# A change to a kernel

A Trainium2 kernel in Tile. Each change is traced through the code before it is run; then its result is given, and at the end why.

## The inputs

From the reference program:

~~~python
kernel_name = 'mk_recurrent_d1_jaxref_r4_6749d9'
~~~

The reference program's inputs, by name, type and shape:

~~~text
L0_attn_x: float32 [8, 512, 512]
L0_attn_Wq: float32 [512, 512]
L0_attn_bq: float32 [512]
L0_attn_Wk: float32 [512, 512]
L0_attn_bk: float32 [512]
L0_attn_Wv: float32 [512, 512]
L0_attn_bv: float32 [512]
L0_attn_Wo: float32 [512, 512]
L0_attn_bo: float32 [512]
L0_ffn_SU_ug: float32 [512]
L0_ffn_SU_dp: float32 [2048]
L0_ffn_Wscale_ug: float32 [4096]
L0_ffn_Wscale_dp: float32 [512]
L0_ffn_W_up: float32 [2048, 512]
L0_ffn_W_gate: float32 [2048, 512]
L0_ffn_W_down: float32 [512, 2048]
~~~

## The kernel

This version passes the check below.

~~~python
from contextlib import ExitStack, contextmanager
import concourse.bass as bass
import concourse.tile as tile
from concourse import mybir
from concourse.masks import make_identity
from concourse._compat import with_exitstack
F32 = mybir.dt.float32
AF = mybir.ActivationFunctionType
ALU = mybir.AluOpType
PSUM = bass.MemoryType.PSUM
DRAM = bass.MemoryType.DRAM
P1, P2, P7, P3, P4, P5, P6 = range(7)
@with_exitstack
def kernel_body(
    ctx: ExitStack,
    tc: tile.TileContext,
    x: bass.AP,
    wq_t: bass.AP,
    wk_t: bass.AP,
    wv_t: bass.AP,
    wo_t: bass.AP,
    wup_t: bass.AP,
    wgate_t: bass.AP,
    wdown_t: bass.AP,
    cols: bass.AP,
    bo: bass.AP,
    wscale_dp: bass.AP,
    out: bass.AP,
):
    nc = tc.nc
    P = 128
    B, L, D = x.shape
    FF = wup_t.shape[1]
    KD = D // P
    NT = L // P
    NF = FF // P
    NG = NF // 2
    NU = NG // 2
    H = L // 2
    EPS = 1e-5
    QSCALE = 32 ** -0.5
    const = ctx.enter_context(tc.tile_pool(name="const", bufs=1))
    xop = ctx.enter_context(tc.tile_pool(name="xop", bufs=1))
    hop = ctx.enter_context(tc.tile_pool(name="hop", bufs=2))
    wpool = ctx.enter_context(tc.tile_pool(name="wpool", bufs=4))
    xin = ctx.enter_context(tc.tile_pool(name="xin", bufs=1))
    t8 = ctx.enter_context(tc.tile_pool(name="t8", bufs=6))
    snap = ctx.enter_context(tc.tile_pool(name="snap", bufs=6))
    small = ctx.enter_context(tc.tile_pool(name="small", bufs=2))
    ps = ctx.enter_context(tc.tile_pool(name="ps", bufs=2, space=PSUM))
    dram = ctx.enter_context(tc.tile_pool(name="dram", bufs=1, space=DRAM))
    @contextmanager
    def background(behind=150):
        at = tc.cur_priority
        tc.cur_priority = at + behind
        yield
        tc.cur_priority = at
    urgent, idle = [], []
    def later(us, fn, *args, soon=False):
        (urgent if soon else idle).append((us, fn, args))
    def pace(ins, us):
        while us > 0 and (urgent or idle):
            t, fn, args = (urgent or idle).pop(0)
            with tc.issue_after(ins.ins):
                fn(*args)
            us -= t
    def catch_up():
        while urgent or idle:
            _, fn, args = (urgent or idle).pop(0)
            fn(*args)
    cols_sb = const.tile([P, cols.shape[1]], F32, tag="cols", name="cols_sb")
    offs = {}
    at = 0
    for name, n in (
        ("bq", KD), ("bk", KD), ("bv", KD), ("su_ug", KD),
        ("su_dp", NF), ("w_up", NF), ("w_gate", NF),
    ):
        offs[name] = at
        at += n
    def col(name, i, n=1):
        return cols_sb[:, offs[name] + i : offs[name] + i + n]
    bo_r = const.tile([P, D], F32, tag="bo_r", name="bo_r")
    ident = const.tile([P, P], F32, tag="ident", name="ident")
    had = const.tile([P, P], F32, tag="had", name="had")
    ones = const.tile([P, 1], F32, tag="ones", name="ones")
    su_ug = const.tile([P, KD], F32, tag="su_ug", name="su_ug")
    su_dp = const.tile([P, NF], F32, tag="su_dp", name="su_dp")
    def load_x(b, t=None, parts=1):
        if t is None:
            t = xin.tile([P, 3, 7, P], F32, tag="x", name=f"x_{b}")
            t = t.rearrange("p c s e -> p (c s e)")[:, : NT * D].rearrange("p (n d) -> p n d", n=NT)
        n = NT // parts
        for i in range(0, NT, n):
            nc.sync.dma_start(
                t[:, i : i + n], x[b, i * P : (i + n) * P, :].rearrange("(n p) d -> p n d", p=P)
            )
        return t
    def layernorm(b, xt, parts=1):
        n = NT // parts
        for i in range(0, NT, n):
            mv = small.tile([P, n, 2], F32, tag="mv", name=f"mv_{b}_{i}")
            for t in range(n):
                st = small.tile([P, 6], F32, tag="st", name=f"st_{b}_{i}_{t}")
                nc.vector.bn_stats(st, xt[:, i + t, :])
                nc.vector.bn_aggr(mv[:, t, :], st)
            rstd = small.tile([P, n], F32, tag="rstd", name=f"rstd_{b}_{i}")
            nc.vector.tensor_scalar(rstd, mv[:, :, 1], EPS, None, ALU.add)
            nc.scalar.activation(rstd, rstd, AF.Sqrt)
            nc.vector.reciprocal(rstd, rstd)
            for t in range(n):
                nc.vector.tensor_scalar(
                    xt[:, i + t, :], xt[:, i + t, :], mv[:, t, 0:1], rstd[:, t : t + 1],
                    ALU.subtract, ALU.mult,
                )
    def first_layernorms(xs):
        mv, rs = (
            snap.tile([P, L], F32, tag="s", name=n)[:, : 4 * NT].rearrange("p (t i) -> p t i", i=2)
            for n in ("mv_first", "rs_first")
        )
        then = []
        def pinned(ins):
            tc.keep_in_program_order(ins)
        for i in range(2 * NT + 1):
            if i < 2 * NT:
                x, r = xs[i // NT][:, i % NT, :], rs[:, i, 0:1]
                st = small.tile([P, 6], F32, tag="st", name=f"st_first_{i}")
                pinned(nc.vector.bn_stats(st, x))
                pinned(nc.vector.bn_aggr(mv[:, i, :], st))
                pinned(nc.vector.tensor_scalar(r, mv[:, i, 1:2], EPS, None, ALU.add))
                nc.scalar.activation(r, r, AF.Sqrt)
            if i:
                x, m, r = xs[(i - 1) // NT][:, (i - 1) % NT, :], mv[:, i - 1, 0:1], rs[:, i - 1, 0:1]
                n = rs[:, i - 1, 1:2]
                pinned(nc.vector.reciprocal(r, r))
                if i <= NT:
                    pinned(nc.vector.scalar_tensor_tensor(n, m, -1.0, r, ALU.mult, ALU.mult))
                    nc.scalar.activation(x, x, AF.Identity, bias=n, scale=r)
                else:
                    pinned(nc.vector.tensor_scalar(x, x, m, r, ALU.subtract, ALU.mult))
    def normalized(b):
        xt = load_x(b)
        d = dram.tile([L, D], F32, tag=f"d_x_{b}", name=f"d_x_{b}")
        kept[f"x_{b}"] = d
        def store():
            nc.sync.dma_start(d.rearrange("(n p) d -> p n d", p=P), xt)
        if b > 3:
            layernorm(b, xt)
            store()
            return
        mv = small.tile([P, NT, 2], F32, tag="mv", name=f"mv_{b}")
        rstd = small.tile([P, NT], F32, tag="rstd", name=f"rstd_{b}")
        def stats(t):
            st = small.tile([P, 6], F32, tag="st", name=f"st_{b}_{t}")
            nc.vector.bn_stats(st, xt[:, t, :])
            nc.vector.bn_aggr(mv[:, t, :], st)
        def root():
            nc.vector.tensor_scalar(rstd, mv[:, :, 1], EPS, None, ALU.add)
            nc.scalar.activation(rstd, rstd, AF.Sqrt)
        def scaled(t):
            if t == 0:
                nc.vector.reciprocal(rstd, rstd)
            nc.vector.tensor_scalar(
                xt[:, t, :], xt[:, t, :], mv[:, t, 0:1], rstd[:, t : t + 1], ALU.subtract, ALU.mult
            )
        def start():
            for t in range(NT):
                later(0.8, stats, t)
            later(0.3, root)
            for t in range(NT):
                later(0.6, scaled, t)
            later(0.0, store)
        at(12, start)
    def squares(b):
        if b % 2:
            z = t8.tile([P, KD, L], F32, tag="t", name=f"z_{b}")
        else:
            z = xin.tile([P, 3, 7, P], F32, tag="x", name=f"z_{b}")
            z = z.rearrange("p c s e -> p (c s e)")[:, : KD * L].rearrange("p (c t) -> p c t", c=KD)
        d = kept[f"x_{b}"].rearrange("(i t) (c j f) -> j t c i f", t=32, j=4, f=32)
        for j in range(4):
            nc.sync.dma_start(z[32 * j : 32 * j + 32].rearrange("p c (i f) -> p c i f", f=32), d[j])
        return z
    def next_tokens(b, xo):
        za, z = squares(b), squares(b + 1)
        def turned(place, z, h):
            for j in range(2):
                later(0.7, nc.vector.transpose, xo[:, place, j : j + 3 : 2, :], z[:, 2 * h + j])
        def less(o, a, b):
            later(1.2, nc.vector.tensor_tensor, xo[:, o, 0:4], xo[:, a, 0:4], xo[:, b, 0:4], ALU.subtract)
        turned(P1, za, 0)
        turned(P2, za, 1)
        def rest():
            turned(P7, z, 0)
            turned(P3, z, 1)
            less(P5, P7, P1)
            less(P6, P3, P5)
            less(P7, P3, P7)
            less(P4, P2, P6)
        at(10, rest)
    def transposed(b, xt, xo):
        s = b % 2
        for t in range(NT):
            pt = ps.tile([P, KD, P], F32, tag="t", name=f"pt_{b}_{t}")
            for c in range(KD):
                nc.tensor.transpose(pt[:, c, :], xt[:, t, c * P : (c + 1) * P], ident)
            q = 2 * (t // 2)
            o = xo[:, :, q : q + 2, t % 2 * P : t % 2 * P + P]
            if s == 0:
                nc.scalar.copy(o[:, P1 : P2 + 1], pt.rearrange("p (h j) t -> p h j t", h=2))
            else:
                b12, b22 = pt[:, 0:2], pt[:, 2:4]
                nc.scalar.copy(o[:, P3], b22)
                nc.vector.tensor_tensor(o[:, P5], b12, o[:, P1], ALU.subtract)
                nc.vector.tensor_tensor(o[:, P6], b22, o[:, P5], ALU.subtract)
                nc.vector.tensor_tensor(o[:, P7], o[:, P3], b12, ALU.subtract)
        if s == 1:
            o = xo[:, :, 0:4]
            nc.vector.tensor_tensor(o[:, P4], o[:, P2], o[:, P6], ALU.subtract)
    def inner_tokens(xo):
        for o, a, b in ((P5, P7, P1), (P6, P3, P5), (P4, P2, P6)):
            later(2.0, nc.vector.tensor_tensor, xo[:, :, o], xo[:, :, a], xo[:, :, b], ALU.subtract)
    def inner_t3(xo, factors):
        for i in factors:
            nc.vector.tensor_tensor(xo[:, i, P7], xo[:, i, P3], xo[:, i, P7], ALU.subtract)
    def encode_tokens(eng, o):
        eng.tensor_tensor(o[..., P5, :], o[..., P7, :], o[..., P1, :], ALU.subtract)
        eng.tensor_tensor(o[..., P6, :], o[..., P3, :], o[..., P5, :], ALU.subtract)
        eng.tensor_tensor(o[..., P4, :], o[..., P2, :], o[..., P6, :], ALU.subtract)
        eng.tensor_tensor(o[..., P7, :], o[..., P3, :], o[..., P7, :], ALU.subtract)
    def encode_weights(eng, w):
        w = w.rearrange("p j s e -> p s j e") if len(w.shape) == 4 else w
        eng.tensor_tensor(w[:, P5], w[:, P7], w[:, P4], ALU.add)
        eng.tensor_tensor(w[:, P6], w[:, P5], w[:, P1], ALU.subtract)
        eng.tensor_tensor(w[:, P3], w[:, P2], w[:, P6], ALU.subtract)
        eng.tensor_tensor(w[:, P7], w[:, P1], w[:, P7], ALU.subtract)
    kept = {}
    inner = {}
    def new_w(name):
        return wpool.tile([P, 2, 7, P], F32, tag="w", name=f"w_{name}")
    def keep_w(name, w):
        d = dram.tile([P, 2 * 7 * P], F32, tag=f"d_{name}", name=f"d_{name}")
        nc.sync.dma_start(d, w.rearrange("p j s e -> p (j s e)"))
        kept[name] = d
        return w
    def stream_w(name):
        w = new_w("%s_%s" % (name[0], name[1] if type(name[1]) is int else "%d_%d" % name[1]))
        if name[0] == "gu":
            u, i = name[1]
            nc.sync.dma_start(w, inner[u][:, i])
        elif name[0] == "down":
            h, i = name[1]
            while wd_made[h] < 4:
                assert urgent or idle
                _, fn, args = (urgent or idle).pop(0)
                fn(*args)
            w = by_factor(w, 4)
            nc.sync.dma_start(w, wd[h][:, i])
        else:
            nc.sync.dma_start(flat(w), kept["%s_%d" % name])
            if name[0] == "o":
                w = by_factor(w)
        return w
    def raw_w(name, src, n0, dn, step, c0, dc):
        w = new_w(name)
        for a in range(2):
            tiles = src[:, c0 + a * dc : c0 + a * dc + P].rearrange("(n p) e -> p n e", p=P)
            for b in range(2):
                n = n0 + b * dn
                place = (P1, P2, P7, P4)[2 * a + b]
                nc.sync.dma_start(w[:, :, place, :], tiles[:, n : n + step + 1 : step])
        return w
    def flat(w):
        return w.rearrange("p j s e -> p (j s e)")
    def by_factor(w, n=1):
        w = flat(w) if len(w.shape) == 4 else w
        w = w[:, : 7 * n * 2 * P] if n == 1 else w[:, : n * 2 * P]
        return w.rearrange("p (s e) -> p s e", e=2 * P)
    def rows_w(w, src, n0, dn):
        for a in range(2):
            for b in range(2):
                n = n0 + b * dn
                nc.sync.dma_start(
                    w[:, (P1, P2, P7, P4)[2 * a + b]], src[n * P : (n + 1) * P, a * 2 * P : (a + 1) * 2 * P]
                )
    wd_made = [0, 0]
    wd = [dram.tile([P, 7, 4, 2 * P], F32, tag=f"d_down_{h}", name=f"d_down_{h}") for h in range(2)]
    def down_w(u, j):
        t = t8.tile([P, 2, 7, P], F32, tag="t", name=f"wd_{u}_{j}")
        w = by_factor(t)
        rows_w(w, wd_f, u + NU * j, NG)
        def encode():
            for o, a, b, op in (
                (P5, P7, P4, ALU.add), (P6, P5, P1, ALU.subtract), (P3, P2, P6, ALU.subtract), (P7, P1, P7, ALU.subtract)
            ):
                later(0.5, nc.vector.tensor_tensor, w[:, o], w[:, a], w[:, b], op)
            later(0.0, store)
        def store():
            nc.sync.dma_start(wd[u // 2][:, :, 2 * (u % 2) + j], w)
            wd_made[u // 2] += 1
        at(8, encode)
    def inner_w(m, u, w0, w1):
        if u not in inner:
            inner[u] = dram.tile([P, 7, 2, 7, P], F32, tag=f"d_gu_{u}", name=f"d_gu_{u}")
        d = inner[u][:, :, ("gate", "up").index(m)]
        def store(c, t):
            nc.sync.dma_start(d[:, :, c, :], t)
        store(P1, w0[:, 0])
        store(P2, w0[:, 1])
        store(P4, w1[:, 1])
        t = xin.tile([P, 3, 7, P], F32, tag="x", name=f"s_{m}_{u}")
        def made(c, i, a, b, op):
            nc.vector.tensor_tensor(t[:, i], a, b, op)
            store(c, t[:, i])
        later(1.0, made, P5, 0, w1[:, 0], w1[:, 1], ALU.add, soon=True)
        later(1.0, made, P6, 1, t[:, 0], w0[:, 0], ALU.subtract, soon=True)
        later(1.0, made, P3, 2, w0[:, 1], t[:, 1], ALU.subtract, soon=True)
        later(1.0, made, P7, 0, w0[:, 0], w1[:, 0], ALU.subtract, soon=True)
    agenda = []
    now = [0, 0]
    def at(place, fn):
        agenda.append((now[0] + place, now[1], fn))
        now[1] += 1
    def advance(n):
        end = now[0] + n
        while agenda and min(agenda)[0] < end:
            step = min(agenda, key=lambda e: e[:2])
            agenda.remove(step)
            now[0] = max(now[0], step[0])
            step[2]()
        now[0] = end
    def drain():
        advance(max([0] + [e[0] + 1 - now[0] for e in agenda]))
    def bank(tag, name, n):
        return ps.tile([P, n, L // n], F32, tag=tag, bufs={"px": 3, "py": 1, "pz": 2, "t": 2}[tag], name=f"{tag}_{name}")
    def group(name, ws, rhs, dst, then, bias=(None, None)):
        n = len(ws)
        u = n
        def product(p, i, first):
            for k in range(n):
                r = rhs(k, i)
                nc.tensor.matmul(
                    p.rearrange("p a t -> p (a t)") if len(r.shape) == 2 else p, ws[k][:, i, :], r,
                    start=(first and k == 0), stop=(k == n - 1), skip_group_check=True,
                )
        def snapshot(what, i):
            s = snap.tile([P, L], F32, tag="s", name=f"{what}_{name}")
            b = bias[min(i, 1)]
            p = px.rearrange("p a t -> p (a t)")
            if b is None:
                nc.scalar.copy(s, p)
            else:
                nc.scalar.activation(s, p, AF.Identity, bias=b)
            return s
        def output(i, s, p):
            pace(nc.vector.tensor_tensor(dst[i], s, p.rearrange("p a t -> p (a t)"), ALU.add), 1.7)
        px, py, pz = (bank(t, name, 2) for t in ("px", "py", "pz"))
        sums = {}
        def p1():
            product(px, P1, True)
            sums["a"] = snapshot("sa", 0)
        def p2():
            product(py, P2, True)
            output(0, sums["a"], py)
        def p6():
            product(px, P6, False)
            sums["b"] = snapshot("sb", 1)
        def p7():
            product(pz, P7, True)
        def p5():
            product(px, P5, False)
            sums["c"] = snapshot("sc", 2)
            output(2, sums["c"], pz)
        def p3():
            product(px, P3, False)
        def p4():
            product(pz, P4, False)
            output(1, sums["b"], pz)
            then(px.rearrange("p a t -> p (a t)"))
        at(0, p1)
        at(u, p2)
        at(3 * u, p6)
        at(5 * u, p7)
        at(6 * u, p5)
        at(9 * u, p3)
        at(11 * u, p4)
        advance(7 * u)
        between()
    def token_groups(name, n, tok, wts, dst, add=None, early=None, done=None, last=None):
        px, py, pz = {}, {}, {}
        sums, ws = {}, {}
        def product(p, i, g, first, ks=None, cs=range(2)):
            if i not in ws:
                ws[i] = wts(i)
            for k in ks or range(n):
                t = tok(k, i)
                for c in cs:
                    nc.tensor.matmul(
                        p[:, c], t[:, (2 * g + c) * P : (2 * g + c + 1) * P], ws[i](k),
                        start=(first and k == 0 and c == cs[0]), stop=(k == n - 1), skip_group_check=True,
                    )
        def read(what, o, a, s, g):
            if o is None:
                o = snap.tile([P, 2, 2 * P], F32, tag="s", name=f"{what}_{name}_{g}")
            if add is None:
                nc.scalar.copy(o, px[g])
            else:
                pace(nc.vector.tensor_tensor(o, px[g], add(a, s, g), ALU.add), 1.3)
            return o
        def output(o, p, a, s, g):
            pace(nc.vector.tensor_tensor(dst(a, s, g), o, p, ALU.add), 1.0)
            if done:
                done(a, s, g)
        def p1(g, ks=None):
            if g not in px:
                px[g] = bank("px", f"{name}_{g}", 2)
            product(px[g], P1, g, True, ks)
            if ks is None or n - 1 in ks:
                sums["a", g] = read("sa", None, 0, 0, g)
        def p7(g, ks=None):
            if g not in pz:
                pz[g] = bank("pz", f"{name}_{g}", 2)
            if g == 1 and last:
                if "t" not in pz:
                    pz["t"] = bank("t", name, 2)
                product(pz[g], P7, g, True, ks, cs=(0,))
                product(pz["t"], P7, g, True, ks, cs=(1,))
            else:
                product(pz[g], P7, g, True, ks)
        def p2(g):
            py[g] = bank("py", f"{name}_{g}", 2)
            product(py[g], P2, g, True)
            output(sums["a", g], py[g], 0, 0, g)
        def p6(g):
            product(px[g], P6, g, False)
            sums["b", g] = read("sb", None, 1, 0, g)
        def p5(g):
            product(px[g], P5, g, False)
            s = read("sc", None, 1, 1, g)
            if g == 0 or not last:
                output(s, pz[g], 1, 1, g)
                return
            for c in range(2):
                nc.vector.tensor_tensor(dst(1, 1, g)[:, c], s[:, c], pz[g if c == 0 else "t"][:, c], ALU.add)
            done(1, 1, g)
        def p3(g):
            product(px[g], P3, g, False)
            read("", dst(0, 1, g), 0, 1, g)
            if done:
                done(0, 1, g)
        def p4(g):
            if g == 0 or not last:
                product(pz[g], P4, g, False)
                output(sums["b", g], pz[g], 1, 0, g)
                return
            for c in range(2):
                p = pz[g if c == 0 else "t"]
                product(p, P4, g, False, cs=(c,))
                nc.vector.tensor_tensor(dst(1, 0, g)[:, c], sums["b", g][:, c], p[:, c], ALU.add)
                last(c)
        steps = [(p, g) for p in (p1, p7) for g in range(2)]
        place = 0
        if early:
            a, b = range(early), range(early, n)
            for p, g in steps:
                at(place, lambda p=p, g=g: p(g, a))
                place += early
            place = max([place] + [e[0] - now[0] for e in agenda])
            for p, g in steps:
                at(place, lambda p=p, g=g: p(g, b))
                place += n - early
            steps = []
        steps += [(p2, 0), (p6, 0), (p2, 1), (p6, 1)]
        steps += [(p, g) for p in (p5, p3, p4) for g in range(2)]
        for p, g in steps:
            at(place, lambda p=p, g=g: p(g))
            place += n
        advance(place)
        between()
    def block_product(name, w, x, out, add, done):
        px, py, pz = (bank(t, name, 2) for t in ("px", "py", "pz"))
        sums = {}
        def product(p, i, first):
            for lane in range(2):
                nc.tensor.matmul(
                    p[:, lane], w[:, lane, i, :], x[:, i, :],
                    start=(first and lane == 0), stop=True, skip_group_check=True,
                )
        def read(what, m, q):
            s = snap.tile([P, 2, H], F32, tag="s", name=f"{what}_{name}")
            if add is None:
                nc.scalar.copy(s, px)
            else:
                nc.vector.tensor_tensor(s, px, add[:, m, :, q], ALU.add)
            return s
        def p1():
            product(px, P1, True)
            sums["a"] = read("sa", 0, 0)
        def p2():
            product(py, P2, True)
            nc.vector.tensor_tensor(out[:, 0, :, 0], sums["a"], py, ALU.add)
        def p7():
            product(pz, P7, True)
        def p6():
            product(px, P6, False)
            sums["b"] = read("sb", 1, 0)
        def p5():
            product(px, P5, False)
            sums["c"] = read("sc", 1, 1)
            nc.vector.tensor_tensor(out[:, 1, :, 1], sums["c"], pz, ALU.add)
        def p3():
            product(px, P3, False)
            if add is None:
                nc.scalar.copy(out[:, 0, :, 1], px)
            else:
                nc.vector.tensor_tensor(out[:, 0, :, 1], px, add[:, 0, :, 1], ALU.add)
        def p4():
            product(pz, P4, False)
            nc.vector.tensor_tensor(out[:, 1, :, 0], sums["b"], pz, ALU.add)
            if done:
                done()
        for place, fn in ((0, p1), (2, p2), (3, p7), (4, p6), (8, p5), (12, p3), (13, p4)):
            at(place, fn)
        advance(7)
    def x_rhs(xo):
        return lambda k, i: xo[:, i, k : k + 3 : 2, :]
    def attention(p, xo, co, get_w):
        def project(m, g, then):
            w = get_w(m, g)
            r = t8.tile([P, 2, 2, L], F32, tag="t", name=f"{m}_{p}_{g}")
            b = (col("b" + m, g), col("b" + m, g + 2))
            def whole(px):
                nc.scalar.activation(r[:, 0, 1], px, AF.Identity, bias=b[0])
                then(r)
            group(
                f"{m}_{p}_{g}", [w[:, 0], w[:, 1]], x_rhs(xo),
                (r[:, 0, 0], r[:, 1, 0], r[:, 1, 1]), whole, b,
            )
        def elu_plus_one(r, name):
            neg = t8.tile([P, 2, 2, L], F32, tag="t", name=f"neg_{name}")
            for h in range(2):
                nc.scalar.activation(neg[:, h], r[:, h], AF.Relu, scale=-1.0)
                nc.scalar.activation(neg[:, h], neg[:, h], AF.Exp, scale=-1.0)
                nc.vector.scalar_tensor_tensor(r[:, h], r[:, h], 1.0, neg[:, h], ALU.add, ALU.max)
        def heads(g):
            phi = {}
            def with_k(k):
                phi["k"] = k
                elu_plus_one(k, f"k_{p}_{g}")
            def with_v(v):
                k = phi["k"]
                for h in range(2):
                    nc.gpsimd.tensor_tensor(v[:, h], v[:, h], k[:, h], ALU.mult)
                at(4, lambda: sums(k, v))
            def sums(k, v):
                for h in range(2):
                    for s in range(2):
                        nc.vector.tensor_tensor_scan(
                            k[:, h, s], ones.to_broadcast([P, L]), v[:, h, s], 0.0, ALU.mult, ALU.add
                        )
            def with_q(q):
                k = phi["k"]
                elu_plus_one(q, f"q_{p}_{g}")
                for h in range(2):
                    nc.vector.scalar_tensor_tensor(
                        co[:, g, h : h + 3 : 2, :], k[:, h], QSCALE, q[:, h], ALU.mult, ALU.mult
                    )
                encode_tokens(nc.gpsimd, co[:, g])
            project("k", g, with_k)
            project("v", g, with_v)
            project("q", g, with_q)
        for g in range(2):
            heads(g)
    def put_by(name, t):
        d = dram.tile([P, NT * D], F32, tag=f"d_{name}", name=f"d_{name}")
        nc.sync.dma_start(d, t.rearrange("p n d -> p (n d)"))
        kept[name] = d
    def fetch(name):
        t = t8.tile([P, NT, D], F32, tag="t", name=name)
        nc.sync.dma_start(t.rearrange("p n d -> p (n d)"), kept[name])
        return t
    def block(t, a, g):
        return t[:, 2 * g : 2 * g + 2, a * 2 * P : (a + 1) * 2 * P]
    def project_out(p, co, get_w):
        ws = [get_w("o", k) for k in range(2)]
        r = [t8.tile([P, NT, D], F32, tag="t", name=f"o_{p}_{s}") for s in range(2)]
        def bias(a, s, g):
            return bo_r[:, a * 2 * P : (a + 1) * 2 * P].unsqueeze(1).to_broadcast([P, 2, 2 * P])
        token_groups(
            f"o_{p}", 2, lambda k, i: co[:, k, i, :], lambda i: lambda k: ws[k][:, i],
            lambda a, s, g: block(r[s], a, g), bias,
        )
        for s in range(2):
            put_by(f"s_{p}_{s}", r[s])
    def gate(p, f, xo, get_w):
        w = get_w("gate", f)
        g = t8.tile([P, 2, 2, L], F32, tag="t", name=f"g_{p}_{f}")
        def with_gate(px):
            nc.scalar.activation(g[:, 0, 0], g[:, 0, 0], AF.Silu, scale=col("w_gate", f))
            nc.scalar.activation(g[:, 0, 1], px, AF.Silu, scale=col("w_gate", f))
            nc.scalar.activation(g[:, 1], g[:, 1], AF.Silu, scale=col("w_gate", f + NG))
        group(
            f"gate_{p}_{f}", [w[:, 0], w[:, 1]], x_rhs(xo),
            (g[:, 0, 0], g[:, 1, 0], g[:, 1, 1]), with_gate,
        )
        return g
    def up(p, f, g, xo, ho, get_w):
        w = get_w("up", f)
        r = t8.tile([P, 2, 2, L], F32, tag="t", name=f"u_{p}_{f}")
        def with_up(px):
            nc.gpsimd.tensor_tensor(ho[:, P1], g[:, 0, 0], r[:, 0, 0], ALU.mult)
            nc.vector.tensor_tensor(ho[:, P7], g[:, 0, 1], px, ALU.mult)
            nc.gpsimd.tensor_tensor(ho[:, P2 : P3 + 1 : 2], g[:, 1], r[:, 1], ALU.mult)
            encode_tokens(nc.gpsimd, ho)
        group(
            f"up_{p}_{f}", [w[:, 0], w[:, 1]], x_rhs(xo),
            (r[:, 0, 0], r[:, 1, 0], r[:, 1, 1]), with_up,
        )
    def hidden_unit(p, u, xo, ho, get_w, last):
        def new(name):
            return t8.tile([P, 2, 2, 2, H], F32, tag="t", name=f"{name}_{p}_{u}")
        def outer(i, out, add=None, done=None):
            w = get_w("gu", (u, i))
            block_product(f"gu_{p}_{u}_{i}", w, xo[:, i], out, add, done)
        def whole(t, lane):
            return t[:, :, lane].rearrange("p m q t -> p m (q t)")
        def sub(eng, c, a, b):
            eng.tensor_tensor(ho[:, :, c], ho[:, :, a], ho[:, :, b], ALU.subtract)
        def gated(t, a, s, eng):
            g = whole(t, 0)
            for m in range(2):
                nc.scalar.activation(g[:, m], g[:, m], AF.Silu, scale=col("w_gate", u + m * NU + a * NG))
            eng.tensor_tensor(ho[:, :, (P1, P7, P2, P3)[2 * a + s]], g, whole(t, 1), ALU.mult)
        eng = nc.vector if last else nc.gpsimd
        ra, rv, ru1 = new("a"), new("v"), new("u1")
        rest = {}
        def with_u1():
            rest["u3"] = r = new("u3")
            for m in range(2):
                nc.gpsimd.tensor_tensor(r[:, m], ru1[:, m], rv[:, m], ALU.add)
        def with_r():
            for m in range(2):
                nc.gpsimd.tensor_tensor(rv[:, m], rv[:, m], rr[:, m], ALU.add)
            gated(rv, 1, 1, nc.gpsimd)
        def with_c12():
            gated(rest["u3"], 0, 1, eng)
            sub(eng, P5, P7, P1)
            sub(eng, P6, P3, P5)
            sub(eng, P7, P3, P7)
        def with_c21():
            gated(ru1, 1, 0, eng)
            sub(eng, P4, P2, P6)
        outer(P1, ra)
        outer(P5, rv)
        outer(P6, ru1, ra, with_u1)
        outer(P2, ra, ra, lambda: gated(ra, 0, 0, nc.gpsimd))
        rr = new("r")
        outer(P7, rr, ru1, with_r)
        while "u3" not in rest:
            advance(1)
        outer(P3, rest["u3"], rest["u3"], with_c12)
        outer(P4, ru1, rr, with_c21)
    def down(p, half, hos, get_w, ds=None, ss=None, ys=None):
        if half == 0:
            ds = [t8.tile([P, NT, D], F32, tag="t", name=f"dn_{p}_{s}") for s in range(2)]
        parts = {}
        final = half == 1 and p == B // 2 - 1
        def rows(s, g, c=None, a=None):
            n = slice(2 * g, 2 * g + 2) if c is None else slice(2 * g + c, 2 * g + c + 1)
            cs = slice(0, D) if a is None else slice(a * 2 * P, (a + 1) * 2 * P)
            nc.sync.dma_start(
                out[2 * p + s, n.start * P : n.stop * P, cs].rearrange("(n p) d -> p n d", p=P),
                ys[s][:, n, cs],
            )
        def gated(a, s, g):
            d, r, y = (block(t[s], a, g) for t in (ds, ss, ys))
            nc.scalar.activation(d, d, AF.Silu)
            (nc.vector if final and (a, s) == (1, 0) else nc.gpsimd).tensor_tensor(r, r, d, ALU.mult)
            nc.vector.tensor_tensor(y, y, r, ALU.add)
            parts[s, g] = parts.get((s, g), 0) + 1
            if final and (a, s, g) == (0, 0, 1):
                rows(s, g, None, a)
            elif parts[s, g] == 2:
                rows(s, g)
        def gated_last(c):
            d, r, y = (block(t[0], 1, 1)[:, c : c + 1] for t in (ds, ss, ys))
            nc.scalar.activation(d, d, AF.Silu)
            nc.vector.tensor_tensor(r, r, d, ALU.mult)
            nc.vector.tensor_tensor(y, y, r, ALU.add)
            rows(0, 1, c, 1)
        def wts(i):
            w = get_w("down", (half, i))
            return lambda k: w[:, k]
        def at_ds(a, s, g):
            return block(ds[s], a, g)
        token_groups(
            f"dn_{p}_{half}", 4, lambda k, i: hos[k // 2][:, k % 2, i, :], wts, at_ds,
            at_ds if half else None, 3 if p == 0 else 2, gated if half else None,
            gated_last if final else None,
        )
        if half == 0:
            for s in range(2):
                put_by(f"d_{p}_{s}", ds[s])
    def load_y(p, s):
        y = t8.tile([P, NT, D], F32, tag="t", name=f"y_{p}_{s}")
        nc.sync.dma_start(y, x[2 * p + s].rearrange("(n p) d -> p n d", p=P))
        return y
    def butterfly(eng, dst, src, h):
        s = src.rearrange("p (a t h) e -> p a t (h e)", t=2, h=h)
        d = dst.rearrange("p (a t h) e -> p a t (h e)", t=2, h=h)
        eng.tensor_tensor(d[:, :, 0], s[:, :, 0], s[:, :, 1], ALU.add)
        eng.tensor_tensor(d[:, :, 1], s[:, :, 0], s[:, :, 1], ALU.subtract)
    def folded_w(name, src, f):
        w = raw_w(f"{name}_{f}", src, 0, 2, 1, f * P, NG * P)
        places = (slice(P1, P7 + 1, 2), slice(P2, P4 + 1, 3))
        rs = []
        def butterflies():
            t = t8.tile([P, 2, 2, 2, 2, P], F32, tag="t", name=f"r_{name}_{f}")
            r2, r = t[:, 0], t[:, 1]
            rs.append(r)
            a, b = (w[:, :, place, :] for place in places)
            nc.vector.tensor_tensor(r2[:, 0], a, b, ALU.add)
            nc.vector.tensor_tensor(r2[:, 1], a, b, ALU.subtract)
            nc.vector.tensor_tensor(r[:, :, 0], r2[:, :, 0], r2[:, :, 1], ALU.add)
            nc.vector.tensor_tensor(r[:, :, 1], r2[:, :, 0], r2[:, :, 1], ALU.subtract)
        def fold():
            for b in range(2):
                p = ps.tile([P, 2, 2, P], F32, tag="t", name=f"pw_{name}_{f}_{b}")
                tc.keep_in_program_order(
                    nc.tensor.matmul(
                        p.rearrange("p j a e -> p (j a e)"), had,
                        rs[0][:, b].rearrange("p j a e -> p (j a e)"), start=True, stop=True,
                    )
                )
                for j in range(2):
                    nc.scalar.activation(
                        w[:, j, places[b], :], p[:, j], AF.Copy, scale=su_ug[:, 2 * b + j : 2 * b + j + 1]
                    )
        def encode():
            encode_weights(nc.vector, w)
            folded[name, f] = w
            if f >= NU:
                with background():
                    inner_w(name, f - NU, folded[name, f - NU], w)
        return w, [(6, butterflies), (5, fold), (9, encode)]
    folded = {}
    wd_f = dram.tile([FF, D], F32, tag="wd_f", name="wd_f")
    def load_down(o):
        nc.sync.dma_start(rs[:, o % 2], wdown_t[:, o * P : (o + 1) * P].rearrange("(c p) e -> p c e", p=P))
    def butterflies_down(o, then):
        r, r2 = rs[:, o % 2], rs[:, 2]
        def half(i, dst, src, h):
            s = src.rearrange("p (a t h) e -> p a t (h e)", t=2, h=h)
            d = dst.rearrange("p (a t h) e -> p a t (h e)", t=2, h=h)
            nc.vector.tensor_tensor(d[:, :, i], s[:, :, 0], s[:, :, 1], (ALU.add, ALU.subtract)[i])
        def scale(i):
            n = r[:, NF // 2 * i : NF // 2 * (i + 1)]
            w = wsc_r[:, o * P : (o + 1) * P].unsqueeze(1).to_broadcast([P, NF // 2, P])
            nc.vector.tensor_tensor(n, n, w, ALU.mult)
        for i in range(2):
            later(1.2, scale, i)
        for h, dst, src in ((8, r2, r), (4, r, r2), (2, r2, r), (1, r, r2)):
            for i in range(2):
                later(1.2, half, i, dst, src, h)
        later(0.0, then)
    def fold_down(o):
        r = rs[:, o % 2]
        for a in range(NF // 4):
            p = ps.tile([P, 4, P], F32, tag="t", name=f"pwd_{o}_{a}")
            tc.keep_in_program_order(
                nc.tensor.matmul(
                    p.rearrange("p c e -> p (c e)"), had,
                    r[:, 4 * a : 4 * a + 4].rearrange("p c e -> p (c e)"), start=True, stop=True,
                )
            )
            for c in range(4):
                nc.scalar.activation(
                    r[:, 4 * a + c], p[:, c], AF.Copy, scale=su_dp[:, 4 * a + c : 4 * a + c + 1]
                )
        nc.sync.dma_start(wd_f[:, o * P : (o + 1) * P].rearrange("(c p) e -> p c e", p=P), r)
    def first_half_down():
        n = 4 * 2 * P
        w = [rd[:, i * n : (i + 1) * n] for i in range(7)]
        for a in range(2):
            for b in range(2):
                t = w[(P1, P2, P7, P4)[2 * a + b]].rearrange("p (u j e) -> u p j e", u=2, j=2)
                d = wd_f[:, a * 2 * P : (a + 1) * 2 * P].rearrange("(b j u p) e -> b u p j e", b=2, j=2, p=P)
                for u in range(2):
                    nc.sync.dma_start(t[u], d[b, u])
        def factors():
            for i, x, y, op in (
                (P5, P7, P4, ALU.add), (P6, P5, P1, ALU.subtract), (P3, P2, P6, ALU.subtract), (P7, P1, P7, ALU.subtract)
            ):
                later(1.2, nc.vector.tensor_tensor, w[i], w[x], w[y], op, soon=True)
            later(0.0, at, 4, store, soon=True)
        def store():
            nc.sync.dma_start(wd[0].rearrange("p i k e -> p (i k e)"), rd)
            wd_made[0] = 4
        at(8, factors)
    sources = {"q": wq_t, "k": wk_t, "v": wv_t}
    def first_w(m, g):
        if m == "gate":
            return folded_w(m, wgate_t, g)
        if m == "up":
            return folded_w(m, wup_t, g)
        name, eng = f"{m}_{g}", nc.gpsimd
        if m == "o":
            t = new_w(name)
            w = by_factor(t)
            rows_w(w, wo_t, g, 2)
        else:
            t = w = raw_w(name, sources[m], 0, 2, 1, g * P, 2 * P)
        def encode():
            encode_weights(eng, w)
            keep_w(name, t)
        return w, [(5, encode)]
    def later_w(m, g):
        return stream_w((m, g)), []
    queue = []
    for p in range(B // 2):
        queue += [(p, m, g) for g in range(2) for m in ("k", "v", "q")]
        for u in range(NU):
            if p == 0:
                queue += [(p, m, f) for m in ("gate", "up") for f in (u, u + NU)]
            else:
                queue += [(p, "gu", (u, i)) for i in (P1, P5, P6, P2, P7, P3, P4)]
            if u == 0:
                at_o = len(queue) - (2 if p == 0 else 0)
                queue[at_o:at_o] = [(p, "o", 0), (p, "o", 1)]
            if u % 2:
                queue += [(p, "down", (u // 2, i)) for i in (P1, P7, P2, P6, P5, P3, P4)]
    ahead = []
    def ask(n):
        while queue and len(ahead) < n:
            p, m, g = queue.pop(0)
            w, steps = (first_w if p == 0 and m != "down" else later_w)(m, g)
            ahead.append({"key": (m, g), "w": w, "steps": steps, "traced": 0, "asked": 0, "place": 0})
    def step_of(e):
        def step():
            if e["traced"] < len(e["steps"]):
                e["traced"] += 1
                e["steps"][e["traced"] - 1][1]()
        return step
    def get_w(m, g):
        ask(3)
        e = ahead.pop(0)
        w = e["w"]
        assert e["key"] == (m, g), (e["key"], m, g)
        for _ in e["steps"]:
            step_of(e)()
        for i, e in enumerate(ahead):
            left = (len(e["steps"]) + 1) // 2 if i > 0 and e["key"][0] != "o" else 0
            while e["asked"] < len(e["steps"]) - left:
                e["place"] = max(now[0] + e["steps"][e["asked"]][0], e["place"] + 4)
                at(e["place"] - now[0], step_of(e))
                e["asked"] += 1
        return w
    xs = [
        load_x(b, hop.tile([P, 2, 7, D], F32, tag="h", name=f"x_{b}")[:, 0, :NT], parts=4 - 2 * b)
        for b in range(2)
    ]
    nc.scalar.dma_start(cols_sb, cols)
    make_identity(nc, ident)
    had2 = t8.tile([P, P], F32, tag="t", name="had2")
    src = ident
    for i in range(7):
        dst = had if i % 2 == 0 else had2
        s = src.rearrange("p (a t h) -> p a t h", t=2, h=1 << i)
        d = dst.rearrange("p (a t h) -> p a t h", t=2, h=1 << i)
        nc.gpsimd.tensor_tensor(d[:, :, 0, :], s[:, :, 0, :], s[:, :, 1, :], ALU.add)
        nc.gpsimd.tensor_tensor(d[:, :, 1, :], s[:, :, 0, :], s[:, :, 1, :], ALU.subtract)
        src = dst
    xo = xop.tile([P, 7, 7, H], F32, tag="xo", name="xo_0")
    first_layernorms(xs)
    for b in range(2):
        transposed(b, xs[b], xo)
    nc.vector.memset(ones, 1.0)
    nc.vector.tensor_scalar(su_ug, col("su_ug", 0, KD), D ** -0.5, None, ALU.mult)
    nc.vector.scalar_tensor_tensor(
        su_dp, col("su_dp", 0, NF), FF ** -0.5, col("w_up", 0, NF), ALU.mult, ALU.mult
    )
    co = hop.tile([P, 2, 7, L], F32, tag="h", name="co_0")
    rd = hop.tile([P, 2, 7, L], F32, tag="h", name="rd").rearrange("p m s t -> p (m s t)")
    rs = rd[:, : 3 * NF * P].rearrange("p (i c e) -> p i c e", i=3, e=P)
    wsc_r = rd[:, 3 * NF * P : 3 * NF * P + D]
    groups = [0]
    def begin_down():
        nc.sync.dma_start(wsc_r, wscale_dp.partition_broadcast(P))
        load_down(0)
        at(12, lambda: chain_down(0))
    def chain_down(o):
        def folded_block():
            fold_down(o)
            if o + 2 < KD:
                at(8, lambda: load_down(o + 2))
            if o + 1 == KD:
                at(8, first_half_down)
        def then():
            at(10, folded_block)
            if o + 1 < KD:
                at(4, lambda: chain_down(o + 1))
        butterflies_down(o, then)
    plan = {
        0: [begin_down], 1: [lambda: load_down(1)],
        2: [lambda: nc.sync.dma_start(bo_r, bo.partition_broadcast(P))],
    }
    for n, u, j in ((16, 2, 0), (17, 2, 1), (18, 3, 0), (19, 3, 1)):
        plan.setdefault(n, []).append(lambda u=u, j=j: down_w(u, j))
    def between():
        for step in plan.pop(groups[0], []):
            with background():
                step()
        groups[0] += 1
    for p in range(B // 2):
        if p:
            catch_up()
            inner_tokens(xo)
            co = hop.tile([P, 2, 7, L], F32, tag="h", name=f"co_{p}")
        attention(p, xo, co, get_w)
        if p:
            catch_up()
            inner_t3(xo, (P1, P5, P6, P2, P7))
            at(9, lambda: inner_t3(xo, (P3, P4)))
        more = p + 1 < B // 2
        hos = []
        for u in range(NU):
            if p == 0:
                gs = [gate(p, u, xo, get_w)]
                gs.append(gate(p, u + NU, xo, get_w))
                if u == 0:
                    project_out(p, co, get_w)
                ho = hop.tile([P, 2, 7, L], F32, tag="h", name=f"ho_{p}_{u}")
                for m in range(2):
                    up(p, u + m * NU, gs[m], xo, ho[:, m], get_w)
            else:
                ho = hop.tile([P, 2, 7, L], F32, tag="h", name=f"ho_{p}_{u}")
                hidden_unit(p, u, xo, ho, get_w, u % 2 == 1)
                if u == 0:
                    project_out(p, co, get_w)
            hos.append(ho)
            if more and u < 2:
                with background():
                    normalized(2 * p + 2 + u)
            if u == 1:
                down(p, 0, hos, get_w)
                hos = []
        if more:
            catch_up()
            next_tokens(2 * p + 2, xo)
        ds = [fetch(f"d_{p}_{s}") for s in range(2)]
        ss, ys = [], []
        at(7, lambda: ss.extend([fetch(f"s_{p}_{s}") for s in range(2)]))
        at(15, lambda: ys.extend([load_y(p, s) for s in range(2)]))
        down(p, 1, hos, get_w, ds, ss, ys)
        drain()
_OUT = (8, 512, 512)
def kernel(**inputs):
    import numpy as np
    import concourse.bacc as bacc
    from concourse.bass_utils import run_bass_kernel_spmd
    a = {k[3:]: np.asarray(v) for k, v in inputs.items()}
    def columns(v):
        return v.reshape(-1, 128).T
    laid = {
        "x": a["attn_x"],
        "wq_t": a["attn_Wq"].T,
        "wk_t": a["attn_Wk"].T,
        "wv_t": a["attn_Wv"].T,
        "wo_t": a["attn_Wo"].T,
        "wup_t": a["ffn_W_up"].T,
        "wgate_t": a["ffn_W_gate"].T,
        "wdown_t": a["ffn_W_down"].T,
        "cols": np.concatenate(
            [
                columns(a[n])
                for n in (
                    "attn_bq", "attn_bk", "attn_bv", "ffn_SU_ug", "ffn_SU_dp", "ffn_Wscale_ug",
                )
            ],
            axis=1,
        ),
        "bo": a["attn_bo"],
        "wscale_dp": a["ffn_Wscale_dp"],
    }
    nc = bacc.Bacc("TRN2", target_bir_lowering=False, num_devices=1)
    arrays, args = {}, []
    for name, v in laid.items():
        v = np.ascontiguousarray(v)
        arrays[f"in_{name}_dram"] = v
        args.append(
            nc.dram_tensor(f"in_{name}_dram", v.shape, mybir.dt.from_np(v.dtype), kind="ExternalInput").ap()
        )
    args.append(nc.dram_tensor("out_0_dram", _OUT, F32, kind="ExternalOutput").ap())
    with tile.TileContext(nc) as tc:
        kernel_body(tc, *args)
    r = run_bass_kernel_spmd(nc, [arrays], core_ids=[0])
    return r.results[0]["out_0_dram"]
~~~

## The check

Each version is built for the chip and then run in the instruction-level simulator with its race detector on. The run must end, and the outputs must be finite and agree with the reference within bounds. A version can fail by a data race, a semaphore race, a deadlock, NaN or inf, wrong values, a read of memory that it has not written, or a refusal by the build. The simulator fills memory that was never written with NaN and refuses most reads of bytes that still belong to an earlier tile. Tile gives a tile its slot at its first write; tiles of one tag take their slots in the order in which the code first writes them, while other ready work may be reordered; a deadlock over slots is found when the kernel is built.

## Change 1, to the kernel above

~~~diff
--- before.py
+++ after.py
@@ -260,8 +260,8 @@
             if name[0] == "o":
                 w = by_factor(w)
         return w
-    def raw_w(name, src, n0, dn, step, c0, dc):
-        w = new_w(name)
+    def raw_w(name, src, n0, dn, step, c0, dc, w=None):
+        w = new_w(name) if w is None else w
         for a in range(2):
             tiles = src[:, c0 + a * dc : c0 + a * dc + P].rearrange("(n p) e -> p n e", p=P)
             for b in range(2):
@@ -709,8 +709,8 @@
         d = dst.rearrange("p (a t h) e -> p a t (h e)", t=2, h=h)
         eng.tensor_tensor(d[:, :, 0], s[:, :, 0], s[:, :, 1], ALU.add)
         eng.tensor_tensor(d[:, :, 1], s[:, :, 0], s[:, :, 1], ALU.subtract)
-    def folded_w(name, src, f):
-        w = raw_w(f"{name}_{f}", src, 0, 2, 1, f * P, NG * P)
+    def folded_w(name, src, f, room=None):
+        w = raw_w(f"{name}_{f}", src, 0, 2, 1, f * P, NG * P, room)
         places = (slice(P1, P7 + 1, 2), slice(P2, P4 + 1, 3))
         rs = []
         def butterflies():
@@ -813,13 +813,26 @@
             encode_weights(eng, w)
             keep_w(name, t)
         return w, [(5, encode)]
+    def weights_ahead(u):
+        def begin(m, src, f):
+            t = t8.tile([P, 2, 7, P], F32, tag="t", name=f"w_{m}_{f}")
+            _, steps = folded_w(m, src, f, t)
+            place = 10
+            for _, step in steps:
+                at(place, step)
+                place += 7
+        at_ = 2
+        for m, src in (("gate", wgate_t), ("up", wup_t)):
+            for f in (u, u + NU):
+                at(at_, lambda m=m, src=src, f=f: begin(m, src, f))
+                at_ += 12
     def later_w(m, g):
         return stream_w((m, g)), []
     queue = []
     for p in range(B // 2):
         queue += [(p, m, g) for g in range(2) for m in ("k", "v", "q")]
         for u in range(NU):
-            if p == 0:
+            if p == 0 and u < NU - 1:
                 queue += [(p, m, f) for m in ("gate", "up") for f in (u, u + NU)]
             else:
                 queue += [(p, "gu", (u, i)) for i in (P1, P5, P6, P2, P7, P3, P4)]
@@ -832,7 +845,7 @@
     def ask(n):
         while queue and len(ahead) < n:
             p, m, g = queue.pop(0)
-            w, steps = (first_w if p == 0 and m != "down" else later_w)(m, g)
+            w, steps = (first_w if p == 0 and m not in ("down", "gu") else later_w)(m, g)
             ahead.append({"key": (m, g), "w": w, "steps": steps, "traced": 0, "asked": 0, "place": 0})
     def step_of(e):
         def step():
@@ -923,7 +936,7 @@
         more = p + 1 < B // 2
         hos = []
         for u in range(NU):
-            if p == 0:
+            if p == 0 and u < NU - 1:
                 gs = [gate(p, u, xo, get_w)]
                 gs.append(gate(p, u + NU, xo, get_w))
                 if u == 0:
@@ -932,6 +945,10 @@
                 for m in range(2):
                     up(p, u + m * NU, gs[m], xo, ho[:, m], get_w)
             else:
+                if p == 0:
+                    catch_up()
+                    inner_t3(xo, (P1, P5, P6, P2, P7))
+                    at(9, lambda: inner_t3(xo, (P3, P4)))
                 ho = hop.tile([P, 2, 7, L], F32, tag="h", name=f"ho_{p}_{u}")
                 hidden_unit(p, u, xo, ho, get_w, u % 2 == 1)
                 if u == 0:
@@ -941,7 +958,11 @@
                 with background():
                     normalized(2 * p + 2 + u)
             if u == 1:
+                if p == 0:
+                    weights_ahead(NU - 1)
                 down(p, 0, hos, get_w)
+                if p == 0:
+                    inner_tokens(xo)
                 hos = []
         if more:
             catch_up()
~~~

### Trace

1. The hunks in order.
- `raw_w` and `folded_w` take an optional destination tile (`w`, `room`).
- `weights_ahead(u)`: four `t8` tiles `[P,2,7,P]`, tag "t" (bufs=6), filled by DMA. Each goes through butterflies (one more `t8` tile "r"), fold (PSUM tag "t") and encode. Begins lie at places 2, 14, 26, 38; steps at +10, +17, +24.
- `queue`: for p=0, u=3 the gate/up entries become seven `gu` entries. `ask` sends them to `later_w`.
- Main loop, p=0, u=3: `catch_up`, `inner_t3`, `hidden_unit`. At u=1: `weights_ahead(3)` before `down`, `inner_tokens(xo)` after it.

Sizes: L=D=512, so KD=NT=4. `wd[h]` holds four entries, so NU=4, NG=8, NF=16.

2. Operands of `hidden_unit`. Does `xo` have inner places 4 to 6 at p=0? `transposed` fills inner 0..3 (`o = xo[:, :, q : q + 2, ...]`). `inner_tokens` writes P5=5, P6=6, P4=4 through `later`, and the `catch_up()` before `inner_t3` forces them. `inner_t3` overwrites inner place 2, which `x_rhs` reads. The up-6 group leaves p3 and p4 pending at 18-14=4 and 22-14=8. These read factors P3 and P4, rewritten only at 9. The order is right.

3. Is `inner[3]` stored before it is streamed? The first `gu` is asked at `get_w("up", 2)`, with ahead = up2, up6, gu. The up-7 encode is at 38+24=62, inside `down`, which advances 82 (step 4). Its four urgent pieces are popped at 74, 78 and, two of them, at output 0 of gate 2. All are traced before up 2, so no KeyError and no unwritten read follows.

4. Places in `down(0,0)`: n=4, early=3. Early steps lie at 0, 3, 6, 9. Then `place = max([place] + [e[0] - now[0] for e in agenda])` sees the begin at 38, so place=38. Four late parts of 1 reach 42; ten steps of 4 reach 82. So p2 is at 42 and 50, p6 at 46 and 54, p5 at 58 and 62, p3 at 66 and 70, p4 at 74 and 78. For half 0 `add` is None, so `read` does not pace. Only six outputs pace, 1.0 each.

5. Buffer `xin`, tag "x", bufs=1. Just before `down`, `normalized(3)` loads `x_3` into the single slot, and `at(12, start)` puts stats, root, scaled and store into `idle`. Is there a pace between 12 and 42? The up-5 tail paces at 8, and nothing paces in between. Gate 7 begins at 14, so its encode is at 38: `inner_w` takes `s_gate_3` from `xin` and puts four `made` calls into `urgent`. `pace` uses `(urgent or idle).pop(0)`, so at 42 the first write of `s_gate_3` is traced before any of the layernorm of `x_3`.
That write must wait for the release of `x_3`, hence for accesses traced later. This alone is not a cycle, since other ready work may go first. The question is what those later accesses depend on.

6. When do the `x_3` pieces get popped? Urgent pieces of gate take 42, 50, 58, 62; those of up take 74, 78 and output 0 of gate 2. Count places now from the start of the gate-2 group. Gate 6 had one step asked in `down`, so fold and encode lie at about 5 and 9, which puts four urgent pieces of unit 2 in the queue. These take output 2 of gate 2 at 12 and output 0 of gate 6 at 16. Then 22 (output 1 of gate 2) takes stats 0 to 2. Place 26 (output 2 of gate 6) takes stats 3, root and scaled 0, and the next scaled pieces come at later outputs.
Each is traced under `with tc.issue_after(ins.ins)`, and `bn_stats` and scaled are Vector instructions like the output, so they cannot be issued before that output.

7. What do those outputs need? Gate 6 writes `g_0_6`, a `t8` tile. Slots of `t8` held meanwhile:
- `w_gate_3` and `w_gate_7` are read by the `made` calls, which need `s_gate_3`, which needs `x_3` released.
- `w_up_3` and `w_up_7` are read for `s_up_3`, the next `xin` tile in order.
So four of six slots stay taken until `x_3` is done. `dn_0_0` and `dn_0_1` use the other two and go after `put_by`; this part resolves.

8. First writes after that: `r_gate_2` (72 in `down`), `r_gate_6` (80), `g_0_2` (gate-2 place 2), `r_up_2` (6), `wd_2_0` (14, the DMA in `down_w` from `between()` at index 16), `g_0_6` (16).
With two slots: `g_0_2` follows `r_gate_2`, `r_up_2` follows `r_gate_6`, and `wd_2_0` follows `r_up_2` after its fold. `g_0_2` is live until `with_up` of up 2. `wd_2_0` is live until its encode pieces, which stand in `idle` behind those of `x_3`. Now 4+2=6 slots are taken and `g_0_6` needs a seventh.

9. Could a slot come free? `g_0_2` needs up 2, whose `u_0_2` is a later tile of the same tag. `wd_2_0` needs its `idle` pieces. The four weight tiles need `x_3`, whose stats 3 and scaled pieces come after an output into `g_0_6`. Each path returns to `g_0_6`.
Does it hang on one place number? Without `wd_2_0`, `g_0_2` and `g_0_6` would fill the two slots and `r_up_6` and `u_0_2` would wait, while scaled 1 to 3 follow up 2's output into `u_0_2`: the same ring. The next `catch_up()` stands at u=3, after these edges are recorded.

10. Remaining places. `down` of half 1 asks at `get_w("gu", (3, P3))`; the encode of the last `down_w` has run by then and the pop loop of `stream_w` completes `wd_made[1]`. `room` has the shape of `new_w`. Nothing else turns up.

11. Weighing: values and `gu` ordering look right. The slot ring `x_3` → `s_gate_3` → four `t8` weight tiles → `g_0_6` → `x_3` follows from the trace order, not from timing, and is met while scheduling. The forecast is a deadlock found at build.

Verdict before the run: it deadlocks (chance of passing: 10 in 100).

### Result

The version deadlocked.

~~~text
DeadlockException: Deadlock detected!
Tile s_gate_3_1425 (needed by I-1446, InstTensorTensor from kernel.py::312) is waiting for a slot of tag 'x' of pool 'xin' (bufs=1); all of that tag's slots are held by x_3_1307.
Tile r_up_6_1711 (needed by I-1712, InstTensorTensor from kernel.py::721) is waiting for a slot of tag 't' of pool 't8' (bufs=6); all of that tag's slots are held by g_0_2_1624, g_0_6_1686, w_gate_3_1323, w_gate_7_1368, w_up_3_1386, w_up_7_1408.
If the tiles on a line above must be live at the same time, raise bufs= for their tag or give some of them another tag.
  line 1014, in kernel: with tile.TileContext(nc) as tc:
~~~

## Trying a fix

Steps 5, 6 and 9 found it: `s_gate_3_1425` waits for `x_3_1307`, and `r_up_6_1711` is step 9's case without `wd_2_0`, `g_0_2` and `g_0_6` beside four weight tiles. The pieces of `x_3` must be traced before place 38, untied to later outputs; `catch_up` supplies that.

~~~diff
--- before.py
+++ after.py
@@ -822,4 +822,5 @@
                 at(place, step)
                 place += 7
+        at(36, catch_up)
         at_ = 2
         for m, src in (("gate", wgate_t), ("up", wup_t)):
~~~

The pieces of `x_3` enter `idle` at 12, so `catch_up` at 36 traces them and the store before the encode at 38; `s_gate_3` then waits only for earlier work. The `t8` count is tight: `u_0_2` makes six with `r_up_6`, and `wd_3_1` stays beside five tiles of `hidden_unit`. Both fit by count. Background priority could shift an order, and values past the build are still unseen. Chance of passing: 77 in 100.

The patched version passed the check.

The run confirms that the build gets past the slot ring and that values and races check out in the simulator; the patched version was not run on a chip. The patch cures the fault. It gives up the pacing of whatever is queued at 36. "must be traced before place 38" is too strict: the first output that pops is at 42. A `catch_up()` just before `inner_w` is another place, untested.

## Why change 1 failed

The rule comes from the check's text: a tile gets its slot at first write, and one tag's tiles are first written in code order. An access deferred behind a later output therefore keeps its tile's slot until that output's own tile has one.

Here the closing link, read from the code, is `u_0_2`: `scaled` 1 to 3 follow up 2's first output, which writes it.

Before the change the folded weights lived in `wpool`, so a late `x_3` did not hold `t8` slots.

On a chip. The build stops while the instructions are being ordered, so no program exists and nothing reaches a chip.

On a chip. The build stops while the instructions are being ordered, so no program exists and nothing reaches a chip.

The trace in hindsight. The verdict was right. Steps 5 to 7 decided it.

Step 8, "`g_0_6` needs a seventh", is false: `g_0_6` holds one of the six slots, `wd_2_0` none, and the waiting tile is `r_up_6`. The message does not say why `wd_2_0` holds none. Step 9, "Each path returns to `g_0_6`", fails likewise, as does the ring through `g_0_6` in step 11. Step 9's alternative, "`r_up_6` and `u_0_2` would wait", fits the message, which names `r_up_6` and not `u_0_2`.

The recount upholds the places in steps 3, 4 and 6, and puts `scaled` 1 to 3 at 30. The values and the `gu` ordering of steps 2, 3 and 10 could not be run in the failing version; the patched version, which leaves those lines as they were, passed.

To carry over. When a change queues work that first writes a tile whose tag may have no free slot, check whether a present holder still has deferred accesses behind that work, and which tiles of other tags stay held until those are issued.
